# A change to a kernel

A Trainium2 kernel in Tile for eight cores. Each change is traced through the code before it is run; then its result is given, and at the end why.

## The inputs

From the reference program:

~~~python
kernel_name = 'mk_seq_postln_d1_jaxref_r4_20a0b9'
_drawn_inputs = setup_float32
def setup_float32(seed: int=0):
    np.random.seed(seed)
    _w = jnp.asarray
    def _L0_attn_setup():
        import jax, jax.numpy as jnp
        import numpy as np
        HIDDEN = 512
        KEY = 512
        EPS = 1e-05
        key = jax.random.key(0)
        k1, k2, k3 = jax.random.split(key, 3)
        B, S = (4, 512)
        x = jax.random.normal(k1, (B, S, HIDDEN), dtype=jnp.float32)
        bq = 1.0 / np.sqrt(HIDDEN)
        qkv = jax.random.uniform(k2, (HIDDEN, KEY * 3), minval=-bq, maxval=bq, dtype=jnp.float32)
        bo = 1.0 / np.sqrt(KEY)
        o_proj = jax.random.uniform(k3, (KEY, HIDDEN), minval=-bo, maxval=bo, dtype=jnp.float32)
        gamma = jnp.ones((HIDDEN,), dtype=jnp.float32)
        beta = jnp.zeros((HIDDEN,), dtype=jnp.float32)
        return {'x': x, 'qkv': qkv, 'o_proj': o_proj, 'gamma': gamma, 'beta': beta}
    _L0_attn_in = _L0_attn_setup()
    def _L0_ffn_setup():
        import jax, jax.numpy as jnp
        import numpy as np
        TOP_K = 2
        key = jax.random.key(0)
        ks = jax.random.split(key, 5)
        B, S, D, INTER, E = (4, 512, 512, 512, 8)
        x = jax.random.normal(ks[0], (B, S, D), dtype=jnp.float32)
        w1 = jax.random.normal(ks[1], (INTER, D), dtype=jnp.float32) * (1.0 / np.sqrt(D))
        w3 = jax.random.normal(ks[2], (INTER, INTER), dtype=jnp.float32) * (1.0 / np.sqrt(INTER))
        w2 = jax.random.normal(ks[3], (D, INTER), dtype=jnp.float32) * (1.0 / np.sqrt(INTER))
        wr = jax.random.normal(ks[4], (E, D), dtype=jnp.float32) * (1.0 / np.sqrt(D))
        return {'x': x, 'w1': w1, 'w3': w3, 'w2': w2, 'wr': wr}
    _L0_ffn_in = _L0_ffn_setup()
    _d = {'L0_attn_x': _L0_attn_in['x'], 'L0_attn_qkv': _L0_attn_in['qkv'], 'L0_attn_o_proj': _L0_attn_in['o_proj'], 'L0_attn_gamma': _L0_attn_in['gamma'], 'L0_attn_beta': _L0_attn_in['beta'], 'L0_ffn_w1': _L0_ffn_in['w1'], 'L0_ffn_w3': _L0_ffn_in['w3'], 'L0_ffn_w2': _L0_ffn_in['w2'], 'L0_ffn_wr': _L0_ffn_in['wr']}
    _x0 = _d['L0_attn_x']
    _d['L0_attn_x'] = jax.random.normal(jax.random.fold_in(jax.random.key(0), 1), (4, 2048, 512), dtype=_x0.dtype)
    del _x0
    return _d
def setup_float32(seed=0):
    import zlib
    import numpy as np
    out = dict(_drawn_inputs(seed))
    spreads = {'L0_attn_gamma': (1.0, 0.6), 'L0_attn_beta': (0.0, 0.504)}
    factors = {'L0_attn_qkv': 3.067, 'L0_attn_o_proj': 2.912, 'L0_ffn_w1': 8.0, 'L0_ffn_wr': 8.0}
    for name, (base, spread) in spreads.items():
        noise = np.random.default_rng([zlib.crc32(name.encode()), seed]).standard_normal(out[name].shape)
        drawn = base * np.exp(spread * noise) if base else spread * noise
        out[name] = jnp.asarray(drawn.astype(out[name].dtype))
    for name, factor in factors.items():
        out[name] = (out[name] * factor).astype(out[name].dtype)
    return out
def setup_inputs():
    return {k: jnp.asarray(v).astype(jnp.bfloat16) for k, v in setup_float32(0).items()}
~~~

## The kernel

This version passes the check below. Lines that stand in the diff are not repeated here, as marked.

~~~python
# ... lines 1 to 7 stand in the diff
BF16 = mybir.dt.bfloat16
# ... lines 9 to 25 stand in the diff
    nc = tc.nc
    out = outs[0]
    x = ins["L0_attn_x"]
    qkv, wo = ins["L0_attn_qkv"], ins["L0_attn_o_proj"]
    gam, bet = ins["L0_attn_gamma"], ins["L0_attn_beta"]
    w1, w3, w2, wr = (ins["L0_ffn_" + n] for n in ("w1", "w3", "w2", "wr"))
# ... lines 32 to 92 stand in the diff
                for ci in range(2):
# ... lines 94 to 190 stand in the diff
            ss = []
            for c in range(nch):
                lo, hi = c * 512, min(nk, c * 512 + 512)
                s = ps_s.tile([P, 512], F32, name="s")
                last = c == nch - 1
                for b in range(4):
                    nc.tensor.matmul(s[:, 0:hi - lo], lhsT=yT[:, b, j * P:(j + 1) * P], rhs=zT[:, b, lo:hi],
                                     start=b == 0, stop=b == 3 and not last)
                if last:
                    nc.tensor.matmul(s[:, hi - lo - 256:hi - lo], lhsT=ident[:], rhs=mask[:],
# ... lines 201 to 288 stand in the diff
            nc.vector.tensor_tensor(df[:], m8[:, :, 0], m8[:, :, 1], ALU.subtract)
            th = sm.tile([P, 4], F32, name="th")
            nc.scalar.activation(th[:], df[:], ACT.Tanh, scale=0.5)
            gg = sm.tile([P, 4, 2], F32, name="gg")
            nc.vector.tensor_scalar(gg[:, :, 0], th[:], 0.5, 0.5, ALU.mult, ALU.add)
            nc.vector.tensor_scalar(gg[:, :, 1], th[:], -0.5, 0.5, ALU.mult, ALU.add)
            oh = sm.tile([P, 2, 4, 8], F32, name="oh")
            for k in range(2):
# ... lines 297 to 366 stand in the diff
~~~

## The check

Each version is built for the chip and then run in the instruction-level simulator with its race detector on. The run must end, and the outputs must be finite and agree with the reference within bounds. A version can fail by a data race, a semaphore race, a deadlock, NaN or inf, wrong values, a read of memory that it has not written, or a refusal by the build. The simulator fills memory that was never written with NaN and refuses most reads of bytes that still belong to an earlier tile. Tile gives a tile its slot at its first write; tiles of one tag take their slots in the order in which the code first writes them, while other ready work may be reordered; a deadlock over slots is found when the kernel is built.

## Change 1, to the kernel above

~~~diff
--- before.py
+++ after.py
@@ -1,7 +1,7 @@
 import math
+from contextlib import ExitStack
 import numpy as np
 import concourse.bass as bass
-import concourse.tile as tile
 from concourse import masks, mybir
 from concourse.libnrt import get_dma_mask_from_physical, logical_to_physical_core_id
 F32 = mybir.dt.float32
@@ -9,17 +9,25 @@
 ACT = mybir.ActivationFunctionType
 ALU = mybir.AluOpType
 AX = mybir.AxisListType
+ENG = mybir.EngineType
 P = 128
 NS = 8
 EPS = 1e-5
 NEG = -1e30
+CHIP = [list(range(8))]
 def input_shard_spec():
-    return {"L0_attn_x": (("core_a", "core_b"), None, None)}
+    blk = ("hbm", ("core_a", "core_b"))
+    return {
+        "L0_attn_x": (("core_a", "core_b"), None, None),
+        "L0_attn_o_proj": (None, "hbm"),
+        "L0_ffn_w1": blk,
+        "L0_ffn_w3": blk,
+        "L0_ffn_w2": blk,
+    }
 def _mask_table():
     t = np.zeros((2, P, 2 * P), np.float32)
     s = np.arange(P)
-    tri = np.where(s[None, :] <= s[:, None], 0.0, NEG)
-    t[:, :, :P] = tri
+    t[:, :, :P] = np.where(s[None, :] <= s[:, None], 0.0, NEG)
     t[0, :, P:] = NEG
     return t
 def kernel(tc, ins, outs):
@@ -32,61 +40,88 @@
     isq = 1.0 / math.sqrt(512.0)
     table = nc.inline_tensor(_mask_table(), name="mask_table")
     par_sp = nc.sync.partition_id() % 2
-    par_pool = nc.gpsimd.partition_id() % 2
-    from contextlib import ExitStack
+    pid_pool = nc.gpsimd.partition_id()
     with ExitStack() as st:
         const = st.enter_context(tc.sbuf_pool(name="const", bufs=1))
-        wk = st.enter_context(tc.sbuf_pool(name="wk", bufs=3))
+        wk = st.enter_context(tc.sbuf_pool(name="wk", bufs=2))
         sm = st.enter_context(tc.sbuf_pool(name="sm", bufs=4))
+        dr = st.enter_context(tc.tile_pool(name="dr", bufs=1, space=bass.MemoryType.DRAM))
         ps_s = st.enter_context(tc.psum_pool(name="ps_s", bufs=4))
         ps_t = st.enter_context(tc.psum_pool(name="ps_t", bufs=2))
         ps_m = st.enter_context(tc.psum_pool(name="ps_m", bufs=2))
         ident = const.tile([P, P], BF16, name="ident")
         masks.make_identity(nc, ident[:])
+        nhalf = const.tile([P, 4], F32, name="nhalf")
+        nc.gpsimd.memset(nhalf[:], -0.5)
+        wqk = const.tile([P, 4, 1024], BF16, name="wqk")
+        qv = qkv.rearrange("(b p) n -> p b n", p=P)
+        xs = const.tile([P, 16, 512], BF16, name="xs")
+        xr = x[0].rearrange("(j two q) f -> two q j f", two=2, q=P)
+        xd = xs[:].rearrange("p (j two) f -> p two j f", two=2)
+        def xload(w, j0, n):
+            sel = par_sp if w == 0 else 1 - par_sp
+            nc.sync.dma_start(xd[:, w, j0:j0 + n, :],
+                              xr[bass.ds(sel, 1), :, j0:j0 + n, :].rearrange("o q j f -> q (o j) f"))
+        nc.scalar.dma_start(wqk[:, :, 0:512], qv[:, :, 0:512])
+        xload(0, 0, 2)
+        xload(1, 0, 2)
+        nc.scalar.dma_start(wqk[:, :, 512:1024], qv[:, :, 512:1024])
+        g4 = const.tile([P, 4], BF16, name="g4")
+        b4 = const.tile([P, 4], BF16, name="b4")
+        nc.scalar.dma_start(g4[:], gam.rearrange("(b p) -> p b", p=P))
+        nc.scalar.dma_start(b4[:], bet.rearrange("(b p) -> p b", p=P))
+        xload(0, 2, 2)
+        xload(1, 2, 2)
+        wvn = const.tile([P, 512], BF16, name="wvn")
+        nc.gpsimd.dma_start(wvn[:], qkv.rearrange("(b p) n -> b p n", p=P)[bass.ds(pid_pool // 2, 1), :, 1024:1536]
+                            .rearrange("o p n -> p (o n)"))
+        won = const.tile([P, 4, 256], BF16, name="won")
+        nc.scalar.dma_start(won[:], wo.rearrange("(b p) n -> p b n", p=P))
+        wn = const.tile([P, 3, 2, P], BF16, name="wn")
+        for k, w in enumerate((w1, w3, w2)):
+            nc.scalar.dma_start(wn[:, k], w.rearrange("(b p) n -> p b n", p=P))
         mask = const.tile([P, 2 * P], BF16, name="mask")
-        nc.gpsimd.dma_start(mask[:], table[bass.ds(par_pool, 1)].rearrange("o p f -> p (o f)"))
-        nhalf = const.tile([P, NS], F32, name="nhalf")
-        nc.gpsimd.memset(nhalf[:], -0.5)
+        nc.gpsimd.dma_start(mask[:], table[bass.ds(pid_pool % 2, 1)].rearrange("o p f -> p (o f)"))
+        xload(0, 4, 2)
+        xload(1, 4, 2)
+        xload(0, 6, 2)
+        xload(1, 6, 2)
+        wrs = const.tile([8, 512], BF16, name="wrs")
+        nc.scalar.dma_start(wrs[:], wr[:, :])
         iota8 = const.tile([P, 8], F32, name="iota8")
         nc.gpsimd.iota(iota8[:], [[1, 8]], base=0, channel_multiplier=0,
                        allow_small_or_imprecise_dtypes=True)
         frecv = const.tile([P, 8, 32], F32, name="frecv")
         nc.gpsimd.memset(frecv[:], 0.0)
-        wqkv = const.tile([P, 4, 1536], BF16, name="wqkv")
-        qv = qkv.rearrange("(b p) n -> p b n", p=P)
-        nc.scalar.dma_start(wqkv[:, :, 0:512], qv[:, :, 0:512])
-        nc.sync.dma_start(wqkv[:, :, 512:1024], qv[:, :, 512:1024])
-        g4 = const.tile([P, 4], BF16, name="g4")
-        b4 = const.tile([P, 4], BF16, name="b4")
-        nc.scalar.dma_start(g4[:], gam.rearrange("(b p) -> p b", p=P))
-        nc.scalar.dma_start(b4[:], bet.rearrange("(b p) -> p b", p=P))
-        xs = const.tile([P, 16, 512], BF16, name="xs")
-        xr = x[0].rearrange("(j two q) f -> two q j f", two=2, q=P)
-        xd = xs[:].rearrange("p (j two) f -> p two j f", two=2)
-        for h in range(4):
-            js = slice(2 * h, 2 * h + 2)
-            nc.sync.dma_start(xd[:, 0, js, :], xr[bass.ds(par_sp, 1), :, js, :].rearrange("o q j f -> q (o j) f"))
-            nc.sync.dma_start(xd[:, 1, js, :], xr[bass.ds(1 - par_sp, 1), :, js, :].rearrange("o q j f -> q (o j) f"))
-        nc.scalar.dma_start(wqkv[:, :, 1024:1536], qv[:, :, 1024:1536])
-        wos = const.tile([P, 4, 512], BF16, name="wos")
-        nc.scalar.dma_start(wos[:], wo.rearrange("(b p) n -> p b n", p=P))
-        wn = {}
-        for nme, w in (("w1", w1), ("w3", w3), ("w2", w2)):
-            wn[nme] = const.tile([P, 4, 512], BF16, name="n_" + nme)
-            nc.sync.dma_start(wn[nme][:], w.rearrange("(b p) n -> p b n", p=P))
-        wrs = const.tile([8, 512], BF16, name="wrs")
-        nc.sync.dma_start(wrs[:], wr[:, :])
         gf = const.tile([P, 4], F32, name="gf")
-        nc.vector.tensor_copy(gf[:], g4[:])
         gs = const.tile([P, 4], F32, name="gs")
-        nc.vector.tensor_scalar(gs[:], g4[:], isq, None, ALU.mult)
-        evac_i = [0]
-        def evac(o, i):
-            evac_i[0] += 1
-            if evac_i[0] % 2:
-                nc.scalar.copy(o, i)
-            else:
-                nc.vector.tensor_copy(o, i)
+        wqT = const.tile([P, 4, 512], BF16, name="wqT")
+        wkT = const.tile([P, 4, 512], BF16, name="wkT")
+        mm = const.tile([P, 4, 512], BF16, name="mm")
+        dsb = const.tile([P, 4], BF16, name="dsb")
+        csb = const.tile([P, 4], F32, name="csb")
+        zs = const.tile([P, 16, 512], BF16, name="zs")
+        zT = const.tile([P, 4, 2048], BF16, name="zT")
+        yT = const.tile([P, 4, 1024], BF16, name="yT")
+        wsh = const.tile([P, 4, 256], BF16, name="wsh")
+        wall = const.tile([P, 8, 4, 256], BF16, name="wall")
+        wvT = const.tile([P, 4, P], BF16, name="wvT")
+        bbc = const.tile([P, 4, P], BF16, name="bbc")
+        bo = const.tile([P, 512], F32, name="bo")
+        xb = const.tile([P, NS, 512], F32, name="xb")
+        x1 = const.tile([P, NS, 512], BF16, name="x1")
+        x1T = const.tile([P, 4, NS * P], BF16, name="x1T")
+        ot = const.tile([P, NS, 512], BF16, name="ot")
+        wrT = const.tile([P, 4, 8], BF16, name="wrT")
+        gate = const.tile([P, NS, 8], BF16, name="gate")
+        lgs = const.tile([P, NS, 8], F32, name="lgs")
+        h1 = const.tile([P, 4, NS * P], BF16, name="h1")
+        fs = const.tile([P, 32], F32, name="fs")
+        recv = dr.tile([NS, 7, P, 512], BF16, name="recv")
+        def wfull(k, b):
+            return wall[:, 2 * b:2 * b + 2, k, :]
+        def wcols(k, b, c):
+            return wall[:, 2 * b + c // 2, k, (c % 2) * P:(c % 2 + 1) * P]
         def transpose512(dst, src):
             for c2 in range(2):
                 pt = ps_t.tile([P, 2, 4, P], BF16, name="pt")
@@ -94,97 +129,73 @@
                     for b in range(4):
                         c = 2 * c2 + ci
                         nc.tensor.transpose(pt[:, ci, b, :], src[:, b, c * P:(c + 1) * P], ident[:])
-                evac(dst[:, 2 * c2:2 * c2 + 2, :], pt[:].rearrange("p a b q -> p a (b q)"))
-        wqT = const.tile([P, 4, 512], BF16, name="wqT")
-        wkT = const.tile([P, 4, 512], BF16, name="wkT")
-        transpose512(wqT, wqkv[:, :, 0:512])
-        transpose512(wkT, wqkv[:, :, 512:1024])
-        mm = const.tile([P, 4, 512], BF16, name="mm")
-        for i in range(4):
-            pm = ps_m.tile([P, 512], F32, name="pm")
+                nc.scalar.copy(dst[:, 2 * c2:2 * c2 + 2, :], pt[:].rearrange("p a b q -> p a (b q)"))
+        def fold_qk():
+            for i in range(4):
+                pm = ps_m.tile([P, 512], F32, name="pm")
+                for k in range(4):
+                    nc.tensor.matmul(pm[:], lhsT=wqT[:, k, i * P:(i + 1) * P], rhs=wkT[:, k, :],
+                                     start=k == 0, stop=k == 3)
+                nc.scalar.activation(mm[:, i, :], pm[:], ACT.Identity, scale=gs[:, i:i + 1])
+        def fold_c():
+            pd = ps_s.tile([P, 4], F32, name="s")
             for k in range(4):
-                nc.tensor.matmul(pm[:], lhsT=wqT[:, k, i * P:(i + 1) * P], rhs=wkT[:, k, :],
-                                 start=k == 0, stop=k == 3)
-            nc.scalar.activation(mm[:, i, :], pm[:], ACT.Identity, scale=gs[:, i:i + 1])
-        pd = ps_m.tile([P, 4], F32, name="pm")
-        for k in range(4):
-            for i in range(4):
-                nc.tensor.matmul(pd[:, k:k + 1], lhsT=wqkv[:, i, k * P:(k + 1) * P], rhs=b4[:, i:i + 1],
-                                 start=i == 0, stop=i == 3)
-        dsb = const.tile([P, 4], BF16, name="dsb")
-        nc.vector.tensor_scalar(dsb[:], pd[:], isq, None, ALU.mult)
-        pc = ps_m.tile([P, 4], F32, name="pm")
-        for j in range(4):
-            for k in range(4):
-                nc.tensor.matmul(pc[:, j:j + 1], lhsT=wkT[:, k, j * P:(j + 1) * P], rhs=dsb[:, k:k + 1],
-                                 start=k == 0, stop=k == 3)
-        csb = const.tile([P, 4], F32, name="csb")
-        nc.vector.tensor_tensor(csb[:], pc[:], gf[:], ALU.mult)
-        zs = const.tile([P, 16, 512], BF16, name="zs")
-        zT = const.tile([P, 4, 2048], BF16, name="zT")
-        yT = const.tile([P, 4, 1024], BF16, name="yT")
-        def rstd_pow(o, var, n):
-            nc.gpsimd.tensor_scalar(o, var, EPS, None, ALU.add)
-            nc.gpsimd.tensor_tensor(o, o, nhalf[:, 0:n], ALU.pow)
-        def ln1(h):
+                for i in range(4):
+                    nc.tensor.matmul(pd[:, k:k + 1], lhsT=wqk[:, i, k * P:(k + 1) * P], rhs=b4[:, i:i + 1],
+                                     start=i == 0, stop=i == 3)
+            nc.vector.tensor_scalar(dsb[:], pd[:], isq, None, ALU.mult)
+            pc = ps_s.tile([P, 4], F32, name="s")
+            for j in range(4):
+                for k in range(4):
+                    nc.tensor.matmul(pc[:, j:j + 1], lhsT=wkT[:, k, j * P:(j + 1) * P], rhs=dsb[:, k:k + 1],
+                                     start=k == 0, stop=k == 3)
+            nc.vector.tensor_tensor(csb[:], pc[:], gf[:], ALU.mult)
+        def prep_blocks():
+            pt = ps_t.tile([P, 4, P], BF16, name="pt")
+            for v in range(4):
+                nc.tensor.transpose(pt[:, v, :], wvn[:, v * P:(v + 1) * P], ident[:])
+            nc.scalar.copy(wvT[:], pt[:])
+            pt = ps_t.tile([P, 3, 2, P], BF16, name="pt")
+            for k in range(3):
+                for b in range(2):
+                    nc.tensor.transpose(pt[:, k, b, :], wn[:, k, b, :], ident[:])
+            nc.scalar.copy(wsh[:, 1:4, :], pt[:].rearrange("p k b q -> p k (b q)"))
+            pw = ps_m.tile([P, 256], F32, name="pm")
+            for v in range(4):
+                nc.tensor.matmul(pw[:], lhsT=wvT[:, v, :], rhs=won[:, v, :], start=v == 0, stop=v == 3)
+            nc.scalar.copy(wsh[:, 0, :], pw[:])
+        mvs = {}
+        def ln_stats(h):
             mv = sm.tile([P, 4, 2], F32, name="mv")
             rs = sm.tile([P, 4], F32, name="rs")
             for t in range(4):
                 stt = sm.tile([P, 6], F32, name="stt")
                 nc.vector.bn_stats(stt[:], xs[:, 4 * h + t, :])
                 nc.vector.bn_aggr(mv[:, t, :], stt[:])
-            rstd_pow(rs[:], mv[:, :, 1], 4)
+            nc.gpsimd.tensor_scalar(rs[:], mv[:, :, 1], EPS, None, ALU.add)
+            nc.gpsimd.tensor_tensor(rs[:], rs[:], nhalf[:], ALU.pow)
+            mvs[h] = (mv, rs)
+        def ln_z(h):
+            mv, rs = mvs[h]
             for t in range(4):
                 nc.vector.tensor_scalar(zs[:, 4 * h + t, :], xs[:, 4 * h + t, :], mv[:, t, 0:1], rs[:, t:t + 1],
                                         ALU.subtract, ALU.mult)
-            for j in (2 * h, 2 * h + 1):
-                pt = ps_t.tile([P, 4, 2, P], BF16, name="pt")
-                for t in range(2):
-                    for b in range(4):
-                        nc.tensor.transpose(pt[:, b, t, :], zs[:, 2 * j + t, b * P:(b + 1) * P], ident[:])
-                evac(zT[:, :, j * 256:(j + 1) * 256], pt[:].rearrange("p b t q -> p b (t q)"))
+        def z_transpose(j):
+            pt = ps_t.tile([P, 4, 2, P], BF16, name="pt")
+            for t in range(2):
+                for b in range(4):
+                    nc.tensor.transpose(pt[:, b, t, :], zs[:, 2 * j + t, b * P:(b + 1) * P], ident[:])
+            nc.scalar.copy(zT[:, :, j * 256:(j + 1) * 256], pt[:].rearrange("p b t q -> p b (t q)"))
         def yproj(g):
             for jb in range(4):
-                py = ps_m.tile([P, 512], F32, name="pm")
+                py = ps_m.tile([P, 256], F32, name="pm")
                 for i in range(4):
-                    rhs = zT[:, i, g * 1024:(g + 1) * 1024].rearrange("p (j w q) -> p j w q", w=2, q=P)[:, :, 0, :]
+                    rhs = zT[:, i, g * 512:(g + 1) * 512].rearrange("p (j w q) -> p j w q", w=2, q=P)[:, :, 0, :]
                     nc.tensor.matmul(py[:], lhsT=mm[:, i, jb * P:(jb + 1) * P], rhs=rhs, start=i == 0, stop=i == 3)
-                nc.scalar.activation(yT[:, jb, g * 512:(g + 1) * 512], py[:], ACT.Identity,
+                nc.scalar.activation(yT[:, jb, g * 256:(g + 1) * 256], py[:], ACT.Identity,
                                      scale=gf[:, jb:jb + 1], bias=csb[:, jb:jb + 1])
-        ln1(0)
-        ln1(1)
-        yproj(0)
-        ln1(2)
-        ln1(3)
-        yproj(1)
-        wvT = const.tile([P, 4, 512], BF16, name="wvT")
-        transpose512(wvT, wqkv[:, :, 1024:1536])
-        wvo = const.tile([P, 4, 512], BF16, name="wvo")
-        for i in range(4):
-            pm = ps_m.tile([P, 512], F32, name="pm")
-            for k in range(4):
-                nc.tensor.matmul(pm[:], lhsT=wvT[:, k, i * P:(i + 1) * P], rhs=wos[:, k, :],
-                                 start=k == 0, stop=k == 3)
-            nc.scalar.activation(wvo[:, i, :], pm[:], ACT.Identity, scale=gf[:, i:i + 1])
-        pe = ps_m.tile([P, 4], F32, name="pm")
-        for k in range(4):
-            for i in range(4):
-                nc.tensor.matmul(pe[:, k:k + 1], lhsT=wqkv[:, i, 1024 + k * P:1024 + (k + 1) * P],
-                                 rhs=b4[:, i:i + 1], start=i == 0, stop=i == 3)
-        ebc = const.tile([P, 4, P], BF16, name="ebc")
-        nc.vector.tensor_copy(ebc[:], pe[:].unsqueeze(2).to_broadcast([P, 4, P]))
-        pb = ps_m.tile([P, 512], F32, name="pm")
-        for k in range(4):
-            nc.tensor.matmul(pb[:], lhsT=ebc[:, k, :], rhs=wos[:, k, :], start=k == 0, stop=k == 3)
-        bo = const.tile([P, 512], F32, name="bo")
-        nc.vector.tensor_copy(bo[:], pb[:])
-        x1 = const.tile([P, NS, 512], BF16, name="x1")
-        x1T = const.tile([P, 4, NS * P], BF16, name="x1T")
-        ot = const.tile([P, NS, 512], BF16, name="ot")
-        def attention(j):
-            xb = wk.tile([P, 512], F32, name="xb")
-            nc.gpsimd.tensor_scalar(xb[:], xs[:, 2 * j, :], 2.0, None, ALU.mult)
-            nc.gpsimd.tensor_tensor(xb[:], xb[:], bo[:], ALU.add)
+        S = {}
+        def scores(j):
             nk = (2 * j + 2) * P
             nch = (nk + 511) // 512
             mx = sm.tile([P, 4], F32, name="mx")
@@ -201,88 +212,88 @@
                                      start=False, stop=True)
                 nc.vector.reduce_max(mx[:, c:c + 1], s[:, 0:hi - lo], axis=AX.X)
                 ss.append((s, lo, hi))
+            S[j] = dict(ss=ss, mx=mx, nch=nch)
+        def expo(j):
+            d = S[j]
+            nch = d["nch"]
             nm = sm.tile([P, 1], F32, name="nm")
-            nc.vector.tensor_reduce(nm[:], mx[:, 0:nch], axis=AX.X, op=ALU.max, negate=True)
+            nc.vector.tensor_reduce(nm[:], d["mx"][:, 0:nch], axis=AX.X, op=ALU.max, negate=True)
             pr = wk.tile([P, 2048], BF16, name="pr")
             l4 = sm.tile([P, 4], F32, name="l4")
-            for c, (s, lo, hi) in enumerate(ss):
+            for c, (s, lo, hi) in enumerate(d["ss"]):
                 nc.scalar.activation(pr[:, lo:hi], s[:, 0:hi - lo], ACT.Exp, bias=nm[:], scale=1.0,
                                      accum_out=l4[:, c:c + 1])
-            ls = sm.tile([P, 1], F32, name="ls")
-            nc.vector.reduce_sum(ls[:], l4[:, 0:nch], axis=AX.X)
-            ri = sm.tile([P, 1], F32, name="ri")
-            nc.vector.reciprocal(ri[:], ls[:])
+            d.update(pr=pr, l4=l4)
+        def ptrans(j):
+            d = S[j]
             prT = wk.tile([P, 16, P], BF16, name="prT")
             nt = 2 * j + 2
             for t0 in range(0, nt, 8):
                 n = min(8, nt - t0)
                 pt = ps_t.tile([P, 8, P], BF16, name="pt")
                 for t in range(n):
-                    nc.tensor.transpose(pt[:, t, :], pr[:, (t0 + t) * P:(t0 + t + 1) * P], ident[:])
-                evac(prT[:, t0:t0 + n, :], pt[:, 0:n, :])
+                    nc.tensor.transpose(pt[:, t, :], d["pr"][:, (t0 + t) * P:(t0 + t + 1) * P], ident[:])
+                if t0 == 0:
+                    nc.vector.tensor_copy(prT[:, t0:t0 + n, :], pt[:, 0:n, :])
+                else:
+                    nc.scalar.copy(prT[:, t0:t0 + n, :], pt[:, 0:n, :])
+            d["prT"] = prT
+        def av(j):
+            d = S[j]
+            nt = 2 * j + 2
             po = ps_m.tile([P, 4, P], F32, name="pm")
             for b in range(4):
                 for t in range(nt):
-                    nc.tensor.matmul(po[:, b, :], lhsT=zs[:, t, b * P:(b + 1) * P], rhs=prT[:, t, :],
+                    nc.tensor.matmul(po[:, b, :], lhsT=zs[:, t, b * P:(b + 1) * P], rhs=d["prT"][:, t, :],
                                      start=t == 0, stop=t == nt - 1)
+            ls = sm.tile([P, 1], F32, name="ls")
+            nc.vector.reduce_sum(ls[:], d["l4"][:, 0:d["nch"]], axis=AX.X)
+            ri = sm.tile([P, 1], F32, name="ri")
+            nc.vector.reciprocal(ri[:], ls[:])
             oT = wk.tile([P, 4, P], BF16, name="oT")
-            evac(oT[:], po[:])
+            nc.vector.tensor_tensor(oT[:], po[:], gf[:].unsqueeze(2).to_broadcast([P, 4, P]), ALU.mult)
+            d.update(oT=oT, ri=ri)
+        def wvo(j):
+            d = S[j]
             pu = ps_m.tile([P, 512], F32, name="pm")
             for b in range(4):
-                nc.tensor.matmul(pu[:], lhsT=oT[:, b, :], rhs=wvo[:, b, :], start=b == 0, stop=b == 3)
+                nc.tensor.matmul(pu[:], lhsT=d["oT"][:, b, :], rhs=wfull(0, b), start=b == 0, stop=b == 3)
             u = wk.tile([P, 512], F32, name="u")
-            nc.vector.scalar_tensor_tensor(u[:], pu[:], ri[:], xb[:], ALU.mult, ALU.add)
+            nc.vector.scalar_tensor_tensor(u[:], pu[:], d["ri"][:], xb[:, j, :], ALU.mult, ALU.add)
             stt = sm.tile([P, 6], F32, name="stt")
             mv = sm.tile([P, 2], F32, name="mv2")
             nc.vector.bn_stats(stt[:], u[:])
             nc.vector.bn_aggr(mv[:], stt[:])
-            r1 = sm.tile([P, 1], F32, name="r1")
-            r2 = sm.tile([P, 1], F32, name="r2")
-            rstd_pow(r1[:], mv[:, 1:2], 1)
-            nc.gpsimd.tensor_tensor(r2[:], r1[:], r1[:], ALU.mult)
-            nc.gpsimd.tensor_tensor(r2[:], r2[:], mv[:, 1:2], ALU.mult)
-            rstd_pow(r2[:], r2[:], 1)
-            nc.gpsimd.tensor_tensor(r2[:], r2[:], r1[:], ALU.mult)
-            nc.vector.tensor_scalar(x1[:, j, :], u[:], mv[:, 0:1], r1[:], ALU.subtract, ALU.mult)
-            nc.gpsimd.tensor_scalar(ot[:, j, :], u[:], mv[:, 0:1], r2[:], ALU.subtract, ALU.mult)
-        for j in range(NS):
-            attention(j)
-        w1T = const.tile([P, 4, 512], BF16, name="w1T")
-        w3T = const.tile([P, 4, 512], BF16, name="w3T")
-        w2T = const.tile([P, 4, 512], BF16, name="w2T")
-        transpose512(w1T, wn["w1"])
-        transpose512(w3T, wn["w3"])
-        transpose512(w2T, wn["w2"])
-        wrT = const.tile([P, 4, 8], BF16, name="wrT")
-        ptr = ps_t.tile([P, 4, 8], BF16, name="pt")
-        for b in range(4):
-            nc.tensor.transpose(ptr[:, b, :], wrs[:, b * P:(b + 1) * P], ident[0:8, 0:8])
-        nc.vector.tensor_copy(wrT[:], ptr[:])
-        gate = const.tile([P, NS, 8], BF16, name="gate")
-        h1 = const.tile([P, 4, NS * P], BF16, name="h1")
-        fs = const.tile([P, 32], F32, name="fs")
-        facc = ps_s.tile([P, 4, 8], F32, name="s")
-        for g in range(2):
-            for j2 in range(2):
-                pt = ps_t.tile([P, 4, 2, P], BF16, name="pt")
-                j = 4 * g + 2 * j2
-                for t in range(2):
-                    for b in range(4):
-                        nc.tensor.transpose(pt[:, b, t, :], x1[:, j + t, b * P:(b + 1) * P], ident[:])
-                evac(x1T[:, :, j * P:(j + 2) * P], pt[:].rearrange("p b t q -> p b (t q)"))
-            pl = ps_m.tile([P, 4, 8], F32, name="pm")
-            for t in range(4):
-                j = 4 * g + t
-                for b in range(4):
-                    nc.tensor.matmul(pl[:, t, :], lhsT=x1T[:, b, j * P:(j + 1) * P], rhs=wrT[:, b, :],
-                                     start=b == 0, stop=b == 3)
-            lg = sm.tile([P, 4, 8], F32, name="lg")
-            nc.vector.tensor_copy(lg[:], pl[:])
+            rr = sm.tile([P, 2], F32, name="rr")
+            nc.gpsimd.tensor_scalar(rr[:, 0:1], mv[:, 1:2], EPS, None, ALU.add)
+            nc.gpsimd.tensor_scalar(rr[:, 1:2], mv[:, 1:2], 1.0 + EPS, EPS * EPS, ALU.mult, ALU.add)
+            nc.gpsimd.tensor_tensor(rr[:], rr[:], nhalf[:, 0:2], ALU.pow)
+            d.update(u=u, mv=mv, rr=rr)
+        def norm(j):
+            d = S[j]
+            mv, rr, u = d["mv"], d["rr"], d["u"]
+            nc.vector.tensor_scalar(x1[:, j, :], u[:], mv[:, 0:1], rr[:, 0:1], ALU.subtract, ALU.mult)
+            nb = sm.tile([P, 1], F32, name="nb")
+            nc.vector.tensor_scalar(nb[:], mv[:, 0:1], rr[:, 1:2], -1.0, ALU.mult, ALU.mult)
+            nc.scalar.activation(ot[:, j, :], u[:], ACT.Identity, scale=rr[:, 1:2], bias=nb[:])
+        def x1_transpose(j):
+            pt = ps_t.tile([P, 4, P], BF16, name="pt")
+            for b in range(4):
+                nc.tensor.transpose(pt[:, b, :], x1[:, j, b * P:(b + 1) * P], ident[:])
+            nc.vector.tensor_copy(x1T[:, :, j * P:(j + 1) * P], pt[:])
+        def logits(j):
+            pl = ps_m.tile([P, 8], F32, name="pm")
+            for b in range(4):
+                nc.tensor.matmul(pl[:], lhsT=x1T[:, b, j * P:(j + 1) * P], rhs=wrT[:, b, :],
+                                 start=b == 0, stop=b == 3)
+            nc.vector.tensor_copy(lgs[:, j, :], pl[:])
+        def gates(g):
+            js = slice(4 * g, 4 * g + 4)
             m8 = sm.tile([P, 4, 8], F32, name="m8")
             i8 = sm.tile([P, 4, 8], mybir.dt.uint32, name="i8")
             for t in range(4):
-                nc.vector.max(m8[:, t, :], lg[:, t, :])
-                nc.vector.max_index(i8[:, t, :], m8[:, t, :], lg[:, t, :])
+                nc.vector.max(m8[:, t, :], lgs[:, 4 * g + t, :])
+                nc.vector.max_index(i8[:, t, :], m8[:, t, :], lgs[:, 4 * g + t, :])
             idf = sm.tile([P, 4, 2], F32, name="idf")
             nc.vector.tensor_copy(idf[:], i8[:, :, 0:2])
             df = sm.tile([P, 4], F32, name="df")
@@ -297,70 +308,164 @@
                 nc.vector.tensor_tensor(oh[:, k], iota8[:].unsqueeze(1).to_broadcast([P, 4, 8]),
                                         idf[:, :, k:k + 1].to_broadcast([P, 4, 8]), ALU.is_equal)
                 nc.vector.tensor_tensor(oh[:, k], oh[:, k], gg[:, :, k:k + 1].to_broadcast([P, 4, 8]), ALU.mult)
-            nc.vector.tensor_tensor(gate[:, 4 * g:4 * g + 4, :], oh[:, 0], oh[:, 1], ALU.add)
+            nc.vector.tensor_tensor(gate[:, js, :], oh[:, 0], oh[:, 1], ALU.add)
+        def ffn1(g):
             for ib in range(4):
-                ph = ps_m.tile([P, 512], F32, name="pm")
+                ph = ps_s.tile([P, 512], F32, name="s")
                 for b in range(4):
-                    nc.tensor.matmul(ph[:], lhsT=w1T[:, b, ib * P:(ib + 1) * P],
-                                     rhs=x1T[:, b, g * 512:(g + 1) * 512], start=b == 0, stop=b == 3)
+                    nc.tensor.matmul(ph[:], lhsT=wcols(1, b, ib), rhs=x1T[:, b, g * 512:(g + 1) * 512],
+                                     start=b == 0, stop=b == 3)
                 nc.scalar.activation(h1[:, ib, g * 512:(g + 1) * 512], ph[:], ACT.Silu)
-            for t in range(4):
-                j = 4 * g + t
-                ph = ps_m.tile([P, 512], F32, name="pm")
-                for b in range(4):
-                    nc.tensor.matmul(ph[:], lhsT=h1[:, b, j * P:(j + 1) * P], rhs=w3T[:, b, :],
-                                     start=b == 0, stop=b == 3)
-                h2 = wk.tile([P, 512], BF16, name="h2")
-                nc.scalar.activation(h2[:], ph[:], ACT.Silu)
-                for b in range(4):
-                    nc.tensor.matmul(facc[:, b, :], lhsT=h2[:, b * P:(b + 1) * P], rhs=gate[:, j, :],
-                                     start=j == 0 and b == 0, stop=j == NS - 1 and b == 3, skip_group_check=True)
-        nc.vector.tensor_copy(fs[:], facc[:].rearrange("p b e -> p (b e)"))
-        dr = st.enter_context(tc.tile_pool(name="dr", bufs=1, space=bass.MemoryType.DRAM))
-        recv = dr.tile([7, P, NS, 512], BF16, name="recv")
-        outr = out.rearrange("b (j two q) f -> b two q j f", two=2, q=P)
-        with tc.collective(replica_groups=[list(range(8))], shared_outs=[recv[:], frecv[:]], sems=2) as cc:
-            s_out, s_f = cc.sems
-            for arm in tc.SwitchCoreId([mybir.EngineType.Pool], n=128):
+        def ffn2(j):
+            ph = ps_s.tile([P, 512], F32, name="s")
+            for b in range(4):
+                nc.tensor.matmul(ph[:], lhsT=h1[:, b, j * P:(j + 1) * P], rhs=wfull(2, b),
+                                 start=b == 0, stop=b == 3)
+            h2 = wk.tile([P, 512], BF16, name="h2")
+            nc.scalar.activation(h2[:], ph[:], ACT.Silu)
+            S[j]["h2"] = h2
+        facc = []
+        def facc_add(j):
+            if not facc:
+                facc.append(ps_m.tile([P, 4, 8], F32, name="pm"))
+            for b in range(4):
+                nc.tensor.matmul(facc[0][:, b, :], lhsT=S[j]["h2"][:, b * P:(b + 1) * P], rhs=gate[:, j, :],
+                                 start=j == 0 and b == 0, stop=j == NS - 1 and b == 3, skip_group_check=True)
+        outr = out.rearrange("b (j two q) f -> b two j q f", two=2, q=P)
+        def send(cc, arm, dst_ap, src_ap, sem):
+            dst = logical_to_physical_core_id(arm.logical - arm.logical % 8)
+            cc.remote_dma(dst_ap, src_ap, remote_sem=sem, pid=dst % 8, routing_id=arm.pa.rid,
+                          dma_engine_mask=get_dma_mask_from_physical(arm.pa.phys, dst))
+        def arrivals(arm):
+            return sum(get_dma_mask_from_physical(logical_to_physical_core_id(arm.logical + r),
+                                                  arm.pa.phys).bit_count() for r in range(1, 8))
+        def gather(cc, j):
+            for arm in tc.SwitchCoreId([ENG.Pool], n=128):
                 me = arm.logical % 8
-                base = arm.logical - me
                 if me:
-                    dst = logical_to_physical_core_id(base)
-                    m = get_dma_mask_from_physical(arm.pa.phys, dst)
-                    pnc, rid = dst % 8, arm.pa.rid
-                    cc.remote_dma(recv[me - 1], ot[:], remote_sem=s_out, pid=pnc, routing_id=rid,
-                                  dma_engine_mask=m)
-                    cc.remote_dma(frecv[:, me, :], fs[:], remote_sem=s_f, pid=pnc, routing_id=rid,
-                                  dma_engine_mask=m)
-                else:
+                    if j < NS:
+                        send(cc, arm, recv[j, me - 1], ot[:, j, :], cc.sems[j])
+                    else:
+                        send(cc, arm, frecv[:, me, :], fs[:], cc.sems[NS])
+                    continue
+                if j == 0:
                     cc.wait_entry_barrier(synchronizes=[recv[:], frecv[:]])
-                    nc.gpsimd.dma_start(outr[0, 0, 8:P], ot[8:P])
-                    nc.gpsimd.dma_start(outr[0, 0, 0:8, 1:NS], ot[0:8, 1:NS])
-                    n = 0
-                    for r in range(1, 8):
-                        src = logical_to_physical_core_id(base + r)
-                        n += get_dma_mask_from_physical(src, arm.pa.phys).bit_count()
-                    cc.wait_inc(s_out, n, acquire=[recv[:]])
-                    cc.wait_inc(s_f, n, acquire=[frecv[:]])
-                    for r in range(1, 8):
-                        nc.gpsimd.dma_start(outr[r // 2, r % 2], recv[r - 1])
-        nc.vector.tensor_copy(frecv[:, 0, :], fs[:])
-        fsum = const.tile([P, 32], BF16, name="fsum")
-        fsf = const.tile([P, 32], F32, name="fsf")
-        nc.vector.tensor_reduce(fsf[:], frecv[:].rearrange("p r c -> p c r"), axis=AX.X, op=ALU.add)
-        nc.vector.tensor_copy(fsum[:], fsf[:])
-        pf = ps_m.tile([8, 512], F32, name="pm")
-        for b in range(4):
-            nc.tensor.matmul(pf[:], lhsT=fsum[:, b * 8:(b + 1) * 8], rhs=w2T[:, b, :], start=b == 0, stop=b == 3)
-        fin = const.tile([8, 512], F32, name="fin")
-        nc.vector.tensor_tensor(fin[:], pf[:], x1[0:8, 0, :], ALU.add)
-        st8 = const.tile([8, 6], F32, name="st8")
-        mv8 = const.tile([8, 2], F32, name="mv8")
-        r8 = const.tile([8, 1], F32, name="r8")
-        nc.vector.bn_stats(st8[:], fin[:])
-        nc.vector.bn_aggr(mv8[:], st8[:])
-        nc.gpsimd.tensor_scalar(r8[:], mv8[:, 1:2], EPS, None, ALU.add)
-        nc.gpsimd.tensor_tensor(r8[:], r8[:], nhalf[0:8, 0:1], ALU.pow)
-        fo = const.tile([8, 512], BF16, name="fo")
-        nc.vector.tensor_scalar(fo[:], fin[:], mv8[:, 0:1], r8[:], ALU.subtract, ALU.mult)
-        nc.sync.dma_start(out[0, 0:8, :], fo[:])
+                    nc.gpsimd.dma_start(outr[0, 0, 0, 8:P], ot[8:P, 0, :])
+                elif j < NS:
+                    nc.gpsimd.dma_start(outr[0, 0, j], ot[:, j, :])
+                if j > 0:
+                    cc.wait_inc(cc.sems[j - 1], arrivals(arm), acquire=[recv[j - 1]])
+                    nc.gpsimd.dma_start(outr[0, 1, j - 1], recv[j - 1, 0])
+                    nc.gpsimd.dma_start(outr[1:4, :, j - 1], recv[j - 1, 1:7].rearrange("(b t) q f -> b t q f", t=2))
+                if j == NS:
+                    cc.wait_inc(cc.sems[NS], arrivals(arm), acquire=[frecv[:]])
+        ordered = {ENG.PE, ENG.Activation, ENG.DVE}
+        with tc.manual_schedule(engines=ordered):
+            nc.scalar.activation(gs[:, 0:1], nhalf[:, 0:1], ACT.Exp)
+            ln_stats(0)
+            nc.vector.tensor_copy(gf[:], g4[:])
+            nc.vector.tensor_scalar(gs[:], g4[:], isq, None, ALU.mult)
+            transpose512(wqT, wqk[:, :, 0:512])
+            transpose512(wkT, wqk[:, :, 512:1024])
+            fold_qk()
+            ln_z(0)
+            ln_stats(1)
+            fold_c()
+            prep_blocks()
+            with tc.collective(replica_groups=CHIP, shared_outs=[wall[:]], sems=1) as cc:
+                inc = cc.remote_dma_broadcast_einops(
+                    wall[:].rearrange("p r k c -> p r (k c)"), wsh[:].rearrange("p k c -> p (k c)"),
+                    remote_sem=cc.sems[0], repeat="R p f -> S p R f")
+                cc.wait_inc(cc.sems[0], inc, acquire=[wall[:]])
+            z_transpose(0)
+            z_transpose(1)
+            yproj(0)
+            ln_z(1)
+            scores(0)
+            z_transpose(2)
+            z_transpose(3)
+            yproj(1)
+            expo(0)
+            ptr = ps_m.tile([P, 4, 8], BF16, name="pm")
+            for b in range(4):
+                nc.tensor.transpose(ptr[:, b, :], wrs[:, b * P:(b + 1) * P], ident[0:8, 0:8])
+            nc.vector.tensor_copy(wrT[:], ptr[:])
+            nc.vector.tensor_copy(bbc[:], b4[:].unsqueeze(2).to_broadcast([P, 4, P]))
+            with tc.collective(replica_groups=CHIP, shared_outs=[recv[:], frecv[:]], sems=NS + 1) as cc:
+                for j in range(1, NS + 3):
+                    if j < NS:
+                        scores(j)
+                    if 0 <= j - 1 < NS:
+                        ptrans(j - 1)
+                    if j < NS:
+                        expo(j)
+                    if j == 1:
+                        ln_stats(2)
+                        ln_z(2)
+                        z_transpose(4)
+                        z_transpose(5)
+                        yproj(2)
+                    if j == 2:
+                        ln_stats(3)
+                        ln_z(3)
+                        z_transpose(6)
+                        z_transpose(7)
+                        yproj(3)
+                        pb = ps_m.tile([P, 512], F32, name="pm")
+                        for b in range(4):
+                            nc.tensor.matmul(pb[:], lhsT=bbc[:, b, :], rhs=wfull(0, b), start=b == 0, stop=b == 3)
+                        nc.vector.tensor_copy(bo[:], pb[:])
+                        for s in range(NS):
+                            nc.gpsimd.tensor_scalar(xb[:, s, :], xs[:, 2 * s, :], 2.0, None, ALU.mult)
+                            nc.gpsimd.tensor_tensor(xb[:, s, :], xb[:, s, :], bo[:], ALU.add)
+                    if 0 <= j - 2 < NS:
+                        wvo(j - 2)
+                    if 0 <= j - 3 < NS:
+                        x1_transpose(j - 3)
+                        logits(j - 3)
+                    if 0 <= j - 1 < NS:
+                        av(j - 1)
+                    if j == NS:
+                        ffn1(0)
+                        gates(0)
+                    if j == NS + 1:
+                        for t in range(4):
+                            ffn2(t)
+                    if 0 <= j - 2 < NS:
+                        norm(j - 2)
+                    if 0 <= j - 3 < NS:
+                        gather(cc, j - 3)
+                x1_transpose(NS - 1)
+                logits(NS - 1)
+                for t in range(4):
+                    facc_add(t)
+                gates(1)
+                ffn1(1)
+                gather(cc, NS - 1)
+                for t in range(4, NS):
+                    ffn2(t)
+                    if t > 4:
+                        facc_add(t - 1)
+                facc_add(NS - 1)
+                nc.vector.tensor_copy(fs[:], facc[0][:].rearrange("p b e -> p (b e)"))
+                gather(cc, NS)
+            nc.vector.tensor_copy(frecv[:, 0, :], fs[:])
+            fsf = const.tile([P, 32], F32, name="fsf")
+            fsum = const.tile([P, 32], BF16, name="fsum")
+            nc.vector.tensor_reduce(fsf[:], frecv[:].rearrange("p r c -> p c r"), axis=AX.X, op=ALU.add)
+            nc.vector.tensor_copy(fsum[:], fsf[:])
+            pf = ps_s.tile([8, 512], F32, name="s")
+            for b in range(4):
+                nc.tensor.matmul(pf[:], lhsT=fsum[:, b * 8:(b + 1) * 8], rhs=wfull(3, b), start=b == 0, stop=b == 3)
+            fin = const.tile([8, 512], F32, name="fin")
+            nc.vector.tensor_tensor(fin[:], pf[:], x1[0:8, 0, :], ALU.add)
+            st8 = const.tile([8, 6], F32, name="st8")
+            mv8 = const.tile([8, 2], F32, name="mv8")
+            r8 = const.tile([8, 1], F32, name="r8")
+            nc.vector.bn_stats(st8[:], fin[:])
+            nc.vector.bn_aggr(mv8[:], st8[:])
+            nc.gpsimd.tensor_scalar(r8[:], mv8[:, 1:2], EPS, None, ALU.add)
+            nc.gpsimd.tensor_tensor(r8[:], r8[:], nhalf[0:8, 0:1], ALU.pow)
+            fo = const.tile([8, 512], BF16, name="fo")
+            nc.vector.tensor_scalar(fo[:], fin[:], mv8[:, 0:1], r8[:], ALU.subtract, ALU.mult)
+            nc.sync.dma_start(out[0, 0:8, :], fo[:])
~~~

### Trace

1. Hunks in order.
 - Header: `ENG`, `CHIP`; shard specs for `o_proj`, `w1`, `w3`, `w2`; the mask is written in one line.
 - Pools and loads: `wk` has bufs 2, a DRAM pool is opened early, loads become `wqk`, `wvn`, `won`, `wn`, and most const tiles are declared up front, with `recv` now [8, 7, 128, 512].
 - Folds: `fold_qk`, `fold_c` (tag `s`), `prep_blocks` fills `wsh`; a broadcast fills `wall`.
 - Attention is split into `scores`, `expo`, `ptrans`, `av`, `wvo`, `norm`; gamma moves to `oT`; `rr` replaces r1/r2.
 - FFN is split into `logits`, `gates`, `ffn1`, `ffn2`, `facc_add`.
 - `gather(cc, j)` sends a tile per call on `sems[j]`; nine semaphores.
 - A manually ordered main loop, `range(1, NS + 3)`, and a tail.

2. Do the weight blocks assemble? Core r has a = r//2, h = r%2. `wn[:, k]` holds 2 row blocks of 128 columns, so the local weight is [256, 128]: rows from 256h, columns from 128a. The transposes give `wsh[p, k+1, b*128+q] = w[256h+128b+q, 128a+p]`, which is row block a, column half h of w^T. `wfull(k, b)` takes slots 2b and 2b+1, both halves of row block b: 512 columns. `wcols` takes slot 2b+c//2, offset (c%2)*128. For slot 0, `wvn` is row block `pid_pool // 2` of Wv and `won` is column half h of wo, so `pw` is block (a, h) of Wv·wo. The layout agrees.

3. Is gamma or beta lost? `oT = po * gf` scales feature b*128+p by gf[p, b], which matches `po[:, b, :]`. `bbc` times unscaled `wfull(0, b)` gives beta·Wv·wo. For the double norm, the old r2 was 1/sqrt(v+eps) times 1/sqrt(v/(v+eps)+eps), i.e. (v(1+eps)+eps²)^-0.5; the new second column of `rr` raises exactly `1.0 + EPS, EPS * EPS` to -0.5. Algebra holds.

4. Are z and y ready for scores? `yproj(g)` writes yT columns 256g to 256g+255, i.e. j = 2g, 2g+1. `scores(0)` and `scores(1)` use g=0 and zT up to 512, from `z_transpose(0)`, `z_transpose(1)`. `scores(2)` at trip 2 uses g=1, issued before the loop. `scores(4)` uses g=2 from trip 1, and `scores(6)` uses g=3 from trip 2. Each producer is traced earlier.

5. SBUF: the large const tiles come to about 152 KiB (`xs`, `zs`, `zT`, `wall`, `xb` at 16 KiB each, the rest smaller), and `wk` adds 2 × 12 KiB. With small tiles this is well under the roughly 208 KiB the Trainium skill's SBUF page calls usable. PSUM is 4+2+2 banks, and every tile fits one.

6. PSUM slots: `scores(7)` needs all four `s` slots; those of `scores(6)` were last read by `expo(6)` in trip 6. `pm` keeps `facc` in one slot from the tail on; later tail matmuls use tag `s`. No cycle.

7. Does `h2` deadlock with bufs 2? Trip 9 runs `ffn2` for t = 0..3, four `h2` tiles, while `facc_add(0)` comes after the loop. The Silu of `ffn2(2)` on ScalarE waits for `facc_add(0)` on TensorE. TensorE first issues the matmuls of `ffn2(2)` and `ffn2(3)` (four `s` slots suffice), then transposes and logits of tile 7, which need x1 from VectorE and VectorE copies. None of these needs the blocked Silu. So TensorE reaches `facc_add(0)` and frees the slot, provided the ordering is per engine. How `manual_schedule` behaves is not printed, so no finding rests on this.

8. Which trips call `gather`? `for j in range(1, NS + 3)` is j = 1..10. The guard is `if 0 <= j - 3 < NS`. Trip 3 calls `gather(cc, 0)`, trip 6 calls `gather(cc, 3)`, trip 10 calls `gather(cc, 7)`, because 10-3 = 7 < 8. Trip 10 also runs `x1_transpose(7)` and `logits(7)`. After the loop stand `x1_transpose(NS - 1)`, `logits(NS - 1)` and `gather(cc, NS - 1)`: all three for tile 7 again. The transposes and logits repeat the same values and are harmless. The gather is not.

9. Follow the doubled `gather(cc, 7)`. On core 0 each call with j > 0 executes `cc.wait_inc(cc.sems[j - 1], arrivals(arm), acquire=[recv[j - 1]])`, so both calls wait on `sems[6]` for n = `arrivals(arm)`. Senders raise `sems[6]` only in `gather(cc, 6)`, called once (trip 9): n increments in all. The first wait takes those n. The second asks for another n. Does anything else raise `sems[6]`? `send(..., cc.sems[j])` with j = 6 is the only site, and `gather(cc, 6)` is called from trip 9 alone. If `wait_inc` counts increments as its name says, core 0's Pool queue stops here and never reaches `gather(cc, 8)`, `frecv` is never acquired, and the final norm never runs.

10. The sending side: cores 1 to 7 send `recv[7, me-1]` twice and raise `sems[7]` to 2n, against one wait of n in `gather(cc, 8)`. Were the second `sems[6]` wait to pass, the increments of either send could meet that wait, and a second write could land while `recv[7]` is read. The DMA page of the Trainium skill says two DMAs on one engine are not ordered in completion, so the doubled write is itself suspect, though which order the builder adds between them is unseen.

11. Remaining: `outr[1:4, :, j-1]` is [3, 2, 128, 512] against six `recv` slices, which fits; `outr[0, 0, 0, 8:P]` leaves rows 0 to 7 to the last DMA.

12. Weighing: the unmatched second wait on `sems[6]` is certain on every schedule and stands ahead of any wait on `sems[7]`. The duplicate sends could show as a race, but that depends on unseen ordering. The forecast is a hang, found by the build's accounting or by the simulator on core 0.

Verdict before the run: it deadlocks (chance of passing: 6 in 100).

### Result

The version failed with a data race.

~~~text
concourse.bass_interp.WorkerRaceCondition: Worker process crashed during simulation: 1 (exit code 1)
Worker 1 raised bass_rust.RaceCondition: Multi-core race on recv_181: prior op issued by core 3, current op issued by core 3 (detected on core 0)
WRITE(recv_181) without proper synchronization with prior op WRITE(recv_181) that updates collective_8_88 to 16, but this WRITE only waited on collective_8_88 >= 0.
Prior Instruction I-2778 :  PL RemoteDMAHostgenTriggerAnt wait:S[monotonic_255]>=R[Pool_monotonic_255_cnt] out=[dt.bfloat16@recv_181_set+3342336:[[1, 1], [1, 65536]]] in=[dt.bfloat16@ot_175_set+3584:[[4096, 128], [1, 512]]] local_sem_update=SyncUpdate(sync_type='semaphore', id=132, ant_name='DMAHOSTGEN2_88', update_mode='sem-add-imm', update_value=16, update_reg=None) dma_engine_masks=[65535] alu_ops=[0] n_srcs=[1] n_dsts=[1] dst_core_ids=[4] dst_routing_ids=[0] dst_write_sems=[109] dst_write_sem_names=['collective_8_88'] src_core_ids=[256] src_read_sems=[256] src_read_sem_names=['']  layer=ti [cut]
Current Instruction I-3033 :  PL RemoteDMAHostgenTriggerAnt wait:S[monotonic_255]>=R[Pool_monotonic_255_cnt] out=[dt.bfloat16@recv_181_set+3342336:[[1, 1], [1, 65536]]] in=[dt.bfloat16@ot_175_set+3584:[[4096, 128], [1, 512]]] local_sem_update=SyncUpdate(sync_type='semaphore', id=133, ant_name='DMAHOSTGEN3_88', update_mode='sem-add-imm', update_value=16, update_reg=None) dma_engine_masks=[65535] alu_ops=[0] n_srcs=[1] n_dsts=[1] dst_core_ids=[4] dst_routing_ids=[0] dst_write_sems=[109] dst_write_sem_names=['collective_8_88'] src_core_ids=[256] src_read_sems=[256] src_read_sem_names=['']  layer= [cut]
Prior Instruction Traceback:
File "kernel.py", line 437, in kernel
gather(cc, j - 3)
File "kernel.py", line 347, in gather
send(cc, arm, recv[j, me - 1], ot[:, j, :], cc.sems[j])
File "kernel.py", line 337, in send
cc.remote_dma(dst_ap, src_ap, remote_sem=sem, pid=dst % 8, routing_id=arm.pa.rid,
~~~

## Trying a fix

Steps 8 and 10 found it. Instructions I-2778 and I-3033 both write `recv_181` at 3342336 = 7·458752 + 2·65536, thus `recv[7, 2]` from core 3, source offset 3584 = 7·512. The repair must leave one call for tile 7; the loop's trip 10 is wholly redundant.

~~~diff
--- before.py
+++ after.py
@@ -393,5 +393,5 @@
             nc.vector.tensor_copy(bbc[:], b4[:].unsqueeze(2).to_broadcast([P, 4, P]))
             with tc.collective(replica_groups=CHIP, shared_outs=[recv[:], frecv[:]], sems=NS + 1) as cc:
-                for j in range(1, NS + 3):
+                for j in range(1, NS + 2):
                     if j < NS:
                         scores(j)
~~~

Trips end at 9, after `norm(7)` and `gather(cc, 6)`; the tail alone transposes, scores and sends tile 7. Each of the nine semaphores then gets one send per peer and one matching count on core 0, the second claim on `sems[6]` included. No space total changes. The remaining risks are the final `frecv` exchange and FFN tail, which the first fault may have hidden, and the numerical bounds; the two `h2` slots still drain by step 7's order. Chance of passing: 86 in 100.

The patched version passed the check.

The run confirms that one call of `gather` for tile 7 suffices, and that no second fault in the `frecv` exchange or the tail hid behind the first; the patched version was not run on a chip. The patch cures the fault and adds no order. It gives up only trip 10, whose three calls the tail repeats. The forecast's "scores" can only mean `logits(7)`: `scores(7)` runs in trip 7. Its "second claim on `sems[6]`" is removed by the patch, not matched by a further send. No other printed place repeats a send.

## Why change 1 failed

The rule comes from the message: a second write to a slice must be ordered after the first has landed, by a wait on the semaphore that the first one updates or by something that follows such a wait. An arm with `me` nonzero contains no wait on `cc.sems`, and issue from one Pool queue does not order completion, as the Trainium skill's DMA page states. Before the change each peer sent all of `ot[:]` once into its own `recv[me - 1]`, so no slice had a second writer.

On a chip the reported pair writes the same bytes twice from an `ot[:, 7, :]` that `norm(7)` wrote once, in trip 9, so as to those bytes only the checker objects; that the second send also raises `sems[7]` is step 10's other worry.

The trace in hindsight. Step 8 found the doubled call, but steps 9 and 12 ranked its effects wrongly. Step 9 assumed that `wait_inc` itself stops the Pool queue. By default it executes nothing; later accesses to the acquired `recv[6]` wait, and announced counts are waited for at the kernel's end. The next line of the second call, `nc.gpsimd.dma_start(outr[0, 1, j - 1], recv[j - 1, 0])`, is such an access, so by that count the Pool queue would stop there. The excess count on `sems[6]` is a real second fault by step 9's count; a hang from it was not run. The patched version lacks it, because the loop no longer makes the extra call and each count is announced once.

Step 10 reached the right pair, then left it to an order "the builder adds" that is unseen. The printed code already decided it: `send` passes only `remote_sem`, and the sender's arm goes straight to `continue`, so no sender waits for its first arrival. The second write is unordered on every schedule, and the senders, cores 1 to 7, reach it without needing core 0's wait.

Step 10's other worry, that increments of either send could meet the wait on `sems[7]`, was not run alone; it too goes with the loop's extra trip.

To carry over. When a software-pipelined loop gets a hand-written tail, run the guard on the last trip and list which calls the tail repeats; a repeated remote send into the same slice is an unordered second write unless something orders it after the first has arrived, for instance a signal that the receiver sends back after its wait.
